# A change to a kernel

A Trainium2 kernel in raw Bass. Each change is traced through the code before it is run; then its result is given, and at the end why.

## The inputs

From the reference program:

~~~python
kernel_name = 'mk_perceiver_d1_seqx_r4_e4efa0'
~~~

The reference program's inputs, by name, type and shape:

~~~text
x: float32 [8, 64, 256]
ctx_1024: float32 [8, 1024, 256]
L0_xattn_Wq: float32 [256, 1024]
L0_xattn_Wkv: float32 [256, 2048]
L0_xattn_Wo: float32 [1024, 256]
L0_xattn_ln1_w: float32 [256]
L0_xattn_ln1_b: float32 [256]
L0_xattn_ln2_w: float32 [256]
L0_xattn_ln2_b: float32 [256]
L0_attn_norm_w: float32 [256]
L0_attn_norm_b: float32 [256]
L0_attn_W_in: float32 [256, 1024]
L0_attn_conv_w: float32 [512, 4]
L0_attn_conv_b: float32 [512]
L0_attn_x_proj_w: float32 [512, 33]
L0_attn_dt_w: float32 [512]
L0_attn_dt_b: float32 [512]
L0_attn_A_log: float32 [512, 16]
L0_attn_D: float32 [512]
L0_attn_W_out: float32 [512, 256]
L0_ffn_combine_weights: float32 [2048, 8]
L0_ffn_top_idx: int32 [512, 8]
L0_ffn_W1: float32 [8, 256, 1024]
L0_ffn_b1: float32 [8, 1024]
L0_ffn_W2: float32 [8, 1024, 256]
L0_ffn_b2: float32 [8, 256]
~~~

## The kernel

This version passes the check below. Parts that the changes do not touch are left out, as marked.

~~~python
from contextlib import ExitStack
import concourse.bass as bass
from concourse import mybir
F32 = mybir.dt.float32
F32R = mybir.dt.float32r
BF16 = mybir.dt.bfloat16
I32 = mybir.dt.int32
ALU = mybir.AluOpType
ACT = mybir.ActivationFunctionType
X = mybir.AxisListType.X
XY = mybir.AxisListType.XY
ds = bass.ds
P = 128
EPS = 1e-5
def perceiver_kernel(nc, x, ctx_in, Wq, Wkv, Wo, ln1_w, ln1_b, ln2_w, ln2_b,
                     norm_w, norm_b, W_in, conv_w, conv_b, x_proj_w, dt_w, dt_b, A_log, D_skip, W_out,
                     combine_w, top_idx, W1, b1, W2, b2, out):
    B, L, C = x.shape
    S = ctx_in.shape[1]
    INNER = Wq.shape[1]
    DH = 64
    HP = INNER // (2 * DH)
    CK = C // P
    SJ = S // P
    T = B * L
    TT = T // P
    BP = P // L
    DI = conv_w.shape[0]
    DT = DI // P
    TAPS = conv_w.shape[1]
    NS = A_log.shape[1]
    NX = x_proj_w.shape[1]
    E, _, FF = W1.shape
    FT = FF // P
    SC = top_idx.shape[0] // P
    RING = 4
    EG = E // RING
    ROUNDS = T // P
    SCALE = float(DH) ** -0.5
    GT = 4
    MISC = 8
    assert HP == MISC and C == 2 * P and P == 2 * L and SJ == 8 and TT * P == T == 512
    top = ExitStack()
    with top:
        def sem(name):
            return top.enter_context(nc.semaphore(name))
        def sb(stack, name, shape, dt=F32):
            return stack.enter_context(nc.sbuf_tensor(name, shape, dt))
        def row(v):
            return v.rearrange("(a d) -> a d", a=1)
        ident = sb(top, "ident", [P, P])
        x1 = sb(top, "x1", [P, TT, C])
        q_t = sb(top, "q_t", [P, HP, T])
        psum = top.enter_context(nc.psum_tensor("psum", [P, 8, 512], F32))
        att = ExitStack()
        ctx_nat = sb(att, "ctx_nat", [P, SJ, C])
        kvn_hi = [sb(att, "kvn_hi0", [P, SJ, C], F32R), None]
        kvn_lo = [sb(att, "kvn_lo0", [P, SJ, C], F32R), None]
        kvt_hi = [sb(att, f"kvt_hi{i}", [P, CK, S + L], F32R) for i in range(2)]
        kvt_lo = [sb(att, f"kvt_lo{i}", [P, CK, S + L], F32R) for i in range(2)]
        qk_hi = [sb(att, f"qk_hi{i}", [P, CK, HP, 2, L], F32R) for i in range(2)]
        qk_lo = [sb(att, f"qk_lo{i}", [P, CK, HP, 2, L], F32R) for i in range(2)]
        x_lat = sb(att, "x_lat", [P, TT, C])
        lat_cur = sb(att, "lat_cur", [P, C])
        cur_hi = [sb(att, f"cur_hi{i}", [P, C], F32R) for i in range(2)]
        cur_lo = [sb(att, f"cur_lo{i}", [P, C], F32R) for i in range(2)]
        latt_hi = sb(att, "latt_hi", [P, CK, T], F32R)
        latt_lo = sb(att, "latt_lo", [P, CK, T], F32R)
        q_cur = sb(att, "q_cur", [P, HP, 2, L])
        wk_t = sb(att, "wk_t", [P, HP, C])
        wv = sb(att, "wv", [P, CK, INNER])
        wo = sb(att, "wo", [P, HP, C])
        prob = [sb(att, f"prob{i}", [P, S + 2 * L]) for i in range(2)]
        y_n = sb(att, "y_n", [P, C])
        y_t = sb(att, "y_t", [P, CK, P])
# ... lines 76 to 108 left out
        used = [0]
        def part(*shape):
            size = 1
            for n in shape:
                size *= n
            view = room[:, used[0]:used[0] + size]
            used[0] += size
            return view.rearrange("p (a b) -> p a b", b=shape[-1])
        win = part(CK, 2 * DI)
        wout = part(DT, C)
        NR = 64 + NX
# ... lines 120 to 206 left out
        TWO = psum[:, 0:2, :]
        CUT = 364
        LG_A, LG_B = psum[:, 0:2, 0:CUT], psum[:, 2, 0:S + L - 2 * CUT]
        LG_OWN = psum[:, 2, S - 2 * CUT:S + L - 2 * CUT]
        TP, PV, OC, MB = [psum[:, 3, :], psum[:, 4, :]], psum[:, 5, 0:C], psum[:, 6, :], psum[:, 7, :]
        XB = (0, 1, 3, 6)
        GB = (0, 6)
        ld_xlat, ld_vec, ld_wq, ld_wk, ld_wvo, ld_ctx = (sem(n) for n in (
            "ld_xlat", "ld_vec", "ld_wq", "ld_wk", "ld_wvo", "ld_ctx"))
        ld_vec2 = sem("ld_vec2")
        ld_lat = sem("ld_lat")
        ld_mam, ld_idx, ld_comb, ld_b2, ld_out = (sem(n) for n in ("ld_mam", "ld_idx", "ld_comb", "ld_b2", "ld_out"))
        ld_e = [sem(f"ld_e{i}") for i in range(RING)]
        s_dve, s_pool, s_act = sem("s_dve"), sem("s_pool"), sem("s_act")
        s_apart, s_psc, s_lcur, m_rs, f_rs = (sem(n) for n in ("s_apart", "s_psc", "s_lcur", "m_rs", "f_rs"))
        s_id, s_pstat, s_pln, s_platt, s_pevac, s_pq, s_pqe, s_pwk, s_pwke, s_plo = (sem(n) for n in (
            "s_id", "s_pstat", "s_pln", "s_platt", "s_pevac", "s_pq", "s_pqe", "s_pwk", "s_pwke", "s_plo"))
        s_cst, s_cmv, s_cvar, s_crs, s_cnm, s_csh, s_cz, s_cw, s_cn, s_khi, s_klo, s_qcur = (sem(n) for n in (
            "s_cst", "s_cmv", "s_cvar", "s_crs", "s_cnm", "s_csh", "s_cz", "s_cw", "s_cn", "s_khi", "s_klo",
            "s_qcur"))
        s_misc, s_mhi, s_mlo = sem("s_misc"), sem("s_mhi"), sem("s_mlo")
# ... lines 228 to 230 left out
        s_own = sem("s_own")
# ... lines 232 to 245 left out
        def count(b, hp):
            return HP * b + hp + 1
        def back(b, slot, hp, n):
            if hp >= n:
                return b, slot, hp - n
            if isinstance(b, int) and b == 0:
                return None
            return b - 1, 1 - slot, hp - n + HP
        def apart(eng):
            eng.sem_inc(s_apart, 1)
        def misc_count(b, m):
            return MISC * b + m + 1
        def misc_dst(slot, m, hi):
            if m < 4:
                k, a = m // 2, m % 2
                return (qk_hi if hi else qk_lo)[slot][:, k, a * HP // 2:(a + 1) * HP // 2]\
                    .rearrange("p h a l -> p (h a l)")
            h, k = m % 4 // 2, m % 2
            return (kvt_hi if hi else kvt_lo)[slot][:, k, h * 512:(h + 1) * 512]
        first_groups = list(zip(list(range(4, MISC)) + list(range(4)), (7, 2, 0, 1, 3, 4, 5, 6)))
        def half(slot):
            return slice(slot * L, (slot + 1) * L)
        def all_steps(body, drain):
            for b in range(B):
                body(b, b % 2, b < B - 1, b // 2 - 1 if b % 2 == 0 and b > 0 else None)
            drain(B, 0, B // 2 - 1)
        def further_rounds(eng, do_round):
            eng.wait_ge(r_pos, 2)
            longest = eng.value_load(most_i[0:1, 0:1], min_val=0, max_val=T)
            with eng.If(longest > P):
                with eng.Fori(1, ROUNDS) as r:
                    do_round(r)
        block = top.enter_context(nc.Block())
        @block.sync
        def _(sp):
# ... lines 281 to 289 left out
            sp.dma_start(wv[:], wkv[:, :, INNER:2 * INNER]).then_inc(ld_wvo, 16)
            sp.dma_start(wo[:], Wo.rearrange("(h p) n -> p h n", p=P)).then_inc(ld_wvo, 16)
            sp.dma_start(x1[:], x.rearrange("(t b) l c -> (b l) t c", b=BP)).then_inc(ld_wvo, 16)
            def load_latents(b):
                for h in range(2):
                    sp.dma_start(lat_cur[half(h)], x_lat[half(b % BP), b // BP, :]).then_inc(ld_lat, 16)
            sp.wait_ge(s_pln, 1)
            load_latents(0)
            for b in range(1, B):
                sp.wait_ge(s_misc, MISC * b)
                sp.wait_ge(s_klo, b)
                sp.dma_start(ctx_nat[:], ctx_in[b].rearrange("(p j) c -> p j c", j=SJ))\
                    .then_inc(ld_ctx, 16)
                sp.wait_ge(s_lcur, 2 * b)
                load_latents(b)
            sp.wait_ge(s_qcur, 2 * B)
            sp.dma_start(win[:], W_in.rearrange("(k p) n -> p k n", p=P)).then_inc(ld_mam, 16)
            sp.dma_start(wout[:], W_out.rearrange("(k p) n -> p k n", p=P)).then_inc(ld_mam, 16)
            sp.wait_ge(m_pad, 1)
            for first in (0, 64):
                sp.dma_start(wxp[:, :, first:first + NX], x_proj_w.rearrange("(k p) n -> p k n", p=P))\
                    .then_inc(ld_mam, 16)
# ... lines 312 to 322 left out
            def load_expert(e, i):
                sp.dma_start(w1[i][:], W1[ds(e, 1)].rearrange("a (k p) n -> p (a k) n", p=P)).then_inc(ld_e[i], 16)
                sp.dma_start(w2[i][:], W2[ds(e, 1)].rearrange("a (k p) n -> p (a k) n", p=P)).then_inc(ld_e[i], 16)
            sp.wait_ge(s_woe, B // 2)
            sp.dma_start(comb[:], combine_w[0:T, :].rearrange("(t p) e -> p t e", p=P)).then_inc(ld_comb, 16)
# ... lines 328 to 341 left out
            def more_loads(r):
                for e in range(E):
                    sp.wait_ge(f_o, E * r + e - RING + 1)
                    load_expert(e, e % RING)
# ... lines 346 to 351 left out
        def _(pool):
            done = [0]
            def link(ins):
                done[0] += 1
                ins.then_inc(s_pool, 1)
                pool.wait_ge(s_pool, done[0])
# ... lines 358 to 363 left out
            link(pool.memset(mhalf[:], -0.5))
            pool.wait_ge(s_pstat, 1)
            link(pool.tensor_scalar(lvar[:], lmv[:, :, 1], 1.0 + EPS, EPS * EPS, ALU.mult, ALU.add))
            link(pool.tensor_tensor(lscale[:], lvar[:], mhalf[:, 0:TT], ALU.pow))
            link(pool.tensor_tensor(lnm[:], lmv[:, :, 0], lscale[:], ALU.mult))
            pool.tensor_scalar(lshift[:], lnm[:], -1.0, 0.0, ALU.mult, ALU.add).then_inc(s_psc, 1)
            def queries(b):
                pool.wait_ge(s_misc, MISC * (b - 1) + 4)
                apart(pool)
                pool.wait_ge(s_lcur, 2 * b)
                apart(pool)
                for h in range(2):
                    rows = slice(h * DH, (h + 1) * DH)
                    pool.tensor_copy(q_cur[rows, :, h, :], q_t[rows, :, ds(b * L, L)]).then_inc(s_qcur, 1)
                    pool.wait_ge(s_qcur, 2 * b + h + 1)
            def latents(b, slot):
                top_rows = half(0)
                pool.wait_ge(s_klo, b + 1)
                apart(pool)
                pool.wait_ge(ld_lat, 32 * (b + 1))
                pool.tensor_scalar(cur_hi[slot][:], lat_cur[:], 1.0, 0.0, ALU.mult, ALU.add).then_inc(s_lcur, 1)
                pool.wait_ge(s_lcur, 2 * b + 1)
                pool.tensor_tensor(cur_lo[slot][top_rows], lat_cur[top_rows], cur_hi[slot][top_rows].bitcast(F32),
                                   ALU.subtract).then_inc(s_lcur, 1)
            def context(b, slot):
                pool.wait_ge(s_cmv, b + 1)
                apart(pool)
                pool.tensor_scalar(cvar[:], cmv[:, :, 1], 1.0, EPS, ALU.mult, ALU.add).then_inc(s_cvar, 1)
                pool.wait_ge(s_cvar, b + 1)
                pool.tensor_tensor(crstd[:], cvar[:], mhalf[:], ALU.pow).then_inc(s_crs, 1)
                pool.wait_ge(s_crs, b + 1)
                pool.tensor_tensor(cnm[:], cmv[:, :, 0], crstd[:], ALU.mult).then_inc(s_cnm, 1)
                pool.wait_ge(s_cnm, b + 1)
                apart(pool)
                pool.tensor_scalar(cshift[:], cnm[:], -1.0, 0.0, ALU.mult, ALU.add).then_inc(s_csh, 1)
                pool.wait_ge(s_cz, b + 1)
                if isinstance(b, int) and b == 0:
                    pool.wait_ge(ld_vec, 32)
                shape = (P, SJ // 2, C)
                for h in range(2):
                    rows = ctx_nat[:, h * SJ // 2:(h + 1) * SJ // 2, :]
                    pool.tensor_tensor(rows, rows, ln1wb[:, 0:1, :].to_broadcast(shape), ALU.mult).then_inc(s_cw, 1)
                    pool.wait_ge(s_cw, 2 * b + h + 1)
                    pool.tensor_tensor(rows, rows, ln1wb[:, 1:2, :].to_broadcast(shape), ALU.add).then_inc(s_cn, 1)
                pool.wait_ge(s_cn, 2 * b + 2)
                if not (isinstance(b, int) and b < 2):
                    pool.wait_ge(s_pv, HP * (b - 1))
                apart(pool)
                pool.tensor_scalar(kvn_hi[slot][:], ctx_nat[:], 1.0, 0.0, ALU.mult, ALU.add).then_inc(s_khi, 1)
                pool.wait_ge(s_khi, b + 1)
                pool.tensor_tensor(kvn_lo[slot][:], ctx_nat[:], kvn_hi[slot][:].bitcast(F32), ALU.subtract)\
                    .then_inc(s_klo, 1)
            context(0, 0)
            pool.wait_ge(s_pln, 1)
            latents(0, 0)
            pool.wait_ge(s_misc, MISC)
            def body(b, slot, more, pair):
                if more:
                    queries(b + 1)
                    context(b + 1, 1 - slot)
                    latents(b + 1, 1 - slot)
                    pool.wait_ge(s_lcur, 2 * (b + 2))
            all_steps(body, lambda b, slot, pair: None)
            link(pool.memset(wxp[:, :, NX:64], 0.0))
            pool.sem_inc(m_pad, 1)
# ... lines 429 to 467 left out
        def _(dve):
            done = [0]
            def link(ins):
                done[0] += 1
                ins.then_inc(s_dve, 1)
                dve.wait_ge(s_dve, done[0])
            def stats(src, st, mv, j_n):
                for j in range(j_n):
                    last = dve.bn_stats(st[:, j, :], src[:, j, :])
                link(last)
                for j in range(j_n):
                    last = dve.bn_aggr(mv[:, j, :], st[:, j, :])
                return last
            def ctx_stats(b, part):
                if part == 0:
                    dve.wait_ge(ld_ctx, 16 * (b + 1))
                for j in range(part * SJ // 2, (part + 1) * SJ // 2):
                    last = dve.bn_stats(cstat[:, j, :], ctx_nat[:, j, :])
                if part == 1:
                    last.then_inc(s_cst, 1)
                    dve.wait_ge(s_cst, b + 1)
                    apart(dve)
                    for j in range(SJ):
                        last = dve.bn_aggr(cmv[:, j, :], cstat[:, j, :])
                    last.then_inc(s_cmv, 1)
            def misc_lo(b, slot, m, turn=None, where=MB):
                dve.wait_ge(s_mhi, misc_count(b, m if turn is None else turn))
                dve.tensor_tensor(misc_dst(slot, m, False), where,
                                  misc_dst(slot, m, True).bitcast(F32), ALU.subtract).then_inc(s_mlo, 1)
            def ctx_scale(b):
                dve.wait_ge(s_csh, b + 1)
                for j in range(SJ):
                    last = dve.tensor_scalar(ctx_nat[:, j, :], ctx_nat[:, j, :], crstd[:, j:j + 1],
                                             cshift[:, j:j + 1], ALU.mult, ALU.add)
                last.then_inc(s_cz, 1)
# ... lines 503 to 515 left out
            ctx_scale(0)
            dve.wait_ge(s_pevac, 2)
            dve.tensor_tensor(latt_lo[:], TWO, latt_hi[:].bitcast(F32), ALU.subtract).then_inc(s_plo, 1)
            for n, (m, bank) in enumerate(first_groups):
                misc_lo(0, 0, m, n, psum[:, bank, :])
            def tail_lo(part, now):
                b, slot, hp = now
                u = hp % 2
                high, low, where, t0, t1 = {"A": (s_hA, s_lA, TP[0], 0, 4), "B": (s_hB, s_lB, TP[1], 4, 8),
                                            "C": (s_hC, s_lC, TP[0], 8, 9)}[part]
                dve.wait_ge(high, count(b, hp))
                if part == "C":
                    dve.tensor_tensor(pt_hi[u][half(1), SJ, :], where[half(1), 0:P],
                                      pt_hi[u][half(1), SJ, :].bitcast(F32), ALU.subtract).then_inc(low, 1)
                    return
                dve.tensor_tensor(pt_lo[u][:, t0:t1, :], where.rearrange("p (t m) -> p t m", m=P),
                                  pt_hi[u][:, t0:t1, :].bitcast(F32), ALU.subtract).then_inc(low, 1)
            def step(b, slot, hp, live, more, pair):
                p1, p3 = back(b, slot, hp, 1), back(b, slot, hp, 3)
                if live:
                    dve.wait_ge(s_lg, count(b, hp))
                    dve.tensor_reduce(rowmax[slot][:, hp, 0:1], LG_A, XY, ALU.max)
                    dve.tensor_reduce(rowmax[slot][:, hp, 1:2], LG_B, X, ALU.max).then_inc(s_mx, 1)
                    dve.wait_ge(s_mx, count(b, hp))
                    apart(dve)
                    dve.tensor_scalar(nbias[slot][:, hp:hp + 1], rowmax[slot][:, hp, 0:1], rowmax[slot][:, hp, 1:2],
                                      -SCALE, ALU.max, ALU.mult).then_inc(s_nb, 1)
                if p1:
                    tail_lo("A", p1)
                    tail_lo("B", p1)
                    b1_, sl1, hp1 = p1
                    dve.wait_ge(s_exp, count(b1_, hp1))
                    dve.tensor_reduce(den[sl1][:, hp1:hp1 + 1], den_part[sl1][:, hp1, :], X, ALU.add)\
                        .then_inc(s_den, 1)
                    dve.wait_ge(s_den, count(b1_, hp1))
                    dve.reciprocal(rden[sl1][:, hp1:hp1 + 1], den[sl1][:, hp1:hp1 + 1]).then_inc(s_rd, 1)
                if p3:
                    dve.wait_ge(s_yt, count(p3[0], p3[2]))
                    dve.tensor_copy(y_t[:], OC[:, 0:C].rearrange("p (k m) -> p k m", k=CK)).then_inc(s_yte, 1)
                if slot == 0 and hp == 3 and pair is not None:
                    dve.wait_ge(s_wo, pair + 1)
                    dve.tensor_tensor(x1[:, ds(pair, 1), :], x1[:, ds(pair, 1), :], MB[:, 0:C].unsqueeze(1),
                                      ALU.add).then_inc(s_woe, 1)
                if more and hp == MISC - 1:
                    misc_lo(b + 1, 1 - slot, hp)
                if p1:
                    tail_lo("C", p1)
                if more and hp < MISC - 1:
                    if hp < 2:
                        ctx_stats(b + 1, hp)
                    misc_lo(b + 1, 1 - slot, hp)
                    if hp == 2:
                        ctx_scale(b + 1)
            def body(b, slot, more, pair):
                for hp in range(HP):
                    step(b, slot, hp, True, more, pair)
            def drain(b, slot, pair):
                step(b, slot, 0, False, False, pair)
                for hp in (1, 2, 3):
                    p3 = back(b, slot, hp, 3)
                    if p3[0] is not b:
                        dve.wait_ge(s_yt, count(p3[0], p3[2]))
                        dve.tensor_copy(y_t[:], OC[:, 0:C].rearrange("p (k m) -> p k m", k=CK)).then_inc(s_yte, 1)
                    if hp == 3:
                        dve.wait_ge(s_wo, pair + 1)
                        dve.tensor_tensor(x1[:, ds(pair, 1), :], x1[:, ds(pair, 1), :], MB[:, 0:C].unsqueeze(1),
                                          ALU.add).then_inc(s_woe, 1)
# ... lines 583 to 589 left out
            dve.tensor_copy(place_f[:], index[:, 1, :])
            dve.tensor_copy(tile_f[:], index[:, 2, :]).then_inc(r_idx, 1)
            stats(x1, tstat, tmv, TT).then_inc(m_stat, 1)
            dve.wait_ge(m_rs, 1)
# ... lines 594 to 621 left out
            counts = psum[:, 7, 0:TT * E].rearrange("p (e t) -> p t e", t=TT)
            dve.tensor_scalar(valid[:], counts, 1.0, None, ALU.min).then_inc(r_val, 1)
            dve.wait_ge(ld_comb, 32)
            dve.tensor_tensor(coef[:], counts, comb[:], ALU.mult).then_inc(r_val, 1)
            def picks(r):
                if not isinstance(r, int):
                    dve.wait_ge(f_cs, r)
                    dve.wait_ge(f_gat, EG * CK * r)
                    apart(dve)
                    dve.tensor_scalar(slot_of[:], slot_of[:], -float(P), None, ALU.add).then_inc(f_shift, 1)
                    dve.wait_ge(f_shift, r)
                    apart(dve)
                dve.tensor_tensor(pick[:].rearrange("p t e s -> p (t e) s"),
                                  iota_f[:].unsqueeze(1).to_broadcast((P, TT * E, P)),
                                  slot_of[:].rearrange("p t e -> p (t e)").unsqueeze(2).to_broadcast((P, TT * E, P)),
                                  ALU.is_equal).then_inc(f_pick, 1)
# ... lines 638 to 641 left out
            link(dve.tensor_tensor(slot_of[:], psum[:, 7, 64:64 + TT * E].rearrange("p (t e) -> p t e", e=E),
                                   valid[:], ALU.mult))
            dve.tensor_scalar(slot_of[:], slot_of[:], 1.0, None, ALU.subtract).then_inc(r_pos, 1)
            link(dve.tensor_reduce(most[:], psum[:, 7, 128:128 + E], X, ALU.max))
            dve.tensor_copy(most_i[:], most[:]).then_inc(r_pos, 1)
# ... lines 647 to 729 left out
            def next_round(r):
                picks(r)
                expert_round(r)
# ... lines 733 to 738 left out
        def _(act):
# ... lines 740 to 743 left out
            act.wait_ge(s_platt, 1)
            act.activation(latt[:], TWO, ACT.Copy).then_inc(s_pevac, 1)
            act.activation(latt_hi[:], TWO, ACT.Copy).then_inc(s_pevac, 1)
            for t in range(HP):
                act.wait_ge(s_pq, t + 1)
                act.activation(q_t[:, t, :], psum[:, 5 + t % 2, :], ACT.Copy).then_inc(s_pqe, 1)
            act.wait_ge(s_pqe, HP)
            act.wait_ge(s_id, 1)
            for h in range(2):
                rows = slice(h * DH, (h + 1) * DH)
                act.activation(q_cur[rows, :, h, :], q_t[rows, :, 0:L], ACT.Copy).then_inc(s_qcur, 1)
            def misc_hi(b, slot, m, turn=None, where=MB):
                act.wait_ge(s_misc, misc_count(b, m if turn is None else turn))
                act.activation(misc_dst(slot, m, True), where, ACT.Copy).then_inc(s_mhi, 1)
            def own_rows(b, slot):
                for src, dst in ((latt_hi, kvt_hi), (latt_lo, kvt_lo)):
                    act.activation(dst[slot][:, :, S:], src[:, :, ds(b * L, L)].bitcast(F32), ACT.Copy)\
                        .then_inc(s_own, 1)
            for n, (m, bank) in enumerate(first_groups):
                misc_hi(0, 0, m, n, psum[:, bank, :])
            act.wait_ge(s_pevac, 2)
            act.wait_ge(s_plo, 1)
            own_rows(0, 0)
            def tail_hi(part, now):
                b, slot, hp = now
                u = hp % 2
                turned, high, where, t0, t1 = {"A": (s_tA, s_hA, TP[0], 0, 4), "B": (s_tB, s_hB, TP[1], 4, 8),
                                               "C": (s_tC, s_hC, TP[0], 8, 9)}[part]
                act.wait_ge(turned, count(b, hp))
                act.activation(pt_hi[u][:, t0:t1, :],
                               where[:, 0:(t1 - t0) * P].rearrange("p (t m) -> p t m", m=P), ACT.Copy)\
                    .then_inc(high, 1)
            def mean_value(now):
                b, slot, hp = now
                act.wait_ge(s_pv, count(b, hp))
                act.wait_ge(s_rd, count(b, hp))
                before = back(b, slot, hp, 1)
                if before:
                    act.wait_ge(s_yt, count(before[0], before[2]))
                act.activation(y_n[:], PV, ACT.Copy, scale=rden[slot][:, hp:hp + 1]).then_inc(s_y, 1)
            def keep_out(now, pair):
                b, slot, hp = now
                act.wait_ge(s_o, count(b, hp))
                if slot == 0 and pair is not None:
                    act.wait_ge(s_wo, pair + 1)
                act.activation(o_t[:, hp, slot * L:(slot + 1) * L], OC[:, C:C + L], ACT.Copy).then_inc(s_oe, 1)
            def step(b, slot, hp, live, more, pair):
                p1, p2, p3 = (back(b, slot, hp, n) for n in (1, 2, 3))
                if p3:
                    mean_value(p3)
                if p1:
                    if p3:
                        act.wait_ge(s_pv, count(p3[0], p3[2]))
                    tail_hi("A", p1)
                    tail_hi("B", p1)
                if live:
                    act.wait_ge(s_nb, count(b, hp))
                    if p2:
                        act.wait_ge(s_tC, count(p2[0], p2[2]))
                    act.activation(prob[hp % 2][:, 0:2 * CUT].rearrange("p (a n) -> p a n", n=CUT), LG_A, ACT.Exp,
                                   bias=nbias[slot][:, hp:hp + 1], scale=SCALE,
                                   accum_out=den_part[slot][:, hp, 0:1])
                    act.activation(prob[hp % 2][:, 2 * CUT:S + L], LG_B, ACT.Exp, bias=nbias[slot][:, hp:hp + 1],
                                   scale=SCALE, accum_out=den_part[slot][:, hp, 1:2])
                    act.activation(prob[hp % 2][:, S + L:], LG_OWN, ACT.Exp, bias=nbias[slot][:, hp:hp + 1],
                                   scale=SCALE).then_inc(s_exp, 1)
                if more and hp == MISC - 1:
                    misc_hi(b + 1, 1 - slot, hp)
                    own_rows(b + 1, 1 - slot)
                if p1:
                    tail_hi("C", p1)
                if p3:
                    keep_out(p3, pair if hp >= 3 else None)
                if more and hp < MISC - 1:
                    misc_hi(b + 1, 1 - slot, hp)
            def body(b, slot, more, pair):
                for hp in range(HP):
                    step(b, slot, hp, True, more, pair)
            def drain(b, slot, pair):
                step(b, slot, 0, False, False, None)
                for hp in (1, 2):
                    p3 = back(b, slot, hp, 3)
                    mean_value(p3)
                    keep_out(p3, None)
# ... lines 828 to 861 left out
            def b_row(n):
                act.wait_ge(m_b, n + 1)
                if n == 2:
                    act.wait_ge(m_drv0, 1)
                elif n > 2:
                    act.wait_ge(m_drv, n - 2)
                act.activation(bmat[n % 2][:], psum[:, 4, :], ACT.Copy).then_inc(m_bs, 1)
# ... lines 869 to 871 left out
            for n in range(NS):
# ... lines 873 to 885 left out
                if 0 <= job < E:
                    act.wait_ge(f_turn, job + 1)
                    act.activation(pick_t[:, job, :], psum[:, 7, :], ACT.Copy).then_inc(f_turned, 1)
                elif job == E:
                    act.wait_ge(f_ct, 1)
# ... lines 891 to 901 left out
            def turned(r, side):
                for e in range(side * RING, (side + 1) * RING):
                    act.wait_ge(f_turn, E * r + e + 1)
                    act.activation(pick_t[:, e, :], psum[:, 4 + e % RING, :], ACT.Copy).then_inc(f_turned, 1)
# ... lines 906 to 926 left out
            def next_round(r):
                turned(r, 0)
                turned(r, 1)
                expert_round(r)
            further_rounds(act, next_round)
        @block.tensor
        def _(pe):
# ... lines 934 to 947 left out
            last.then_inc(s_platt, 1)
            pe.wait_ge(s_pevac, 1)
            pe.wait_ge(ld_wq, 16)
            for t in range(HP):
                if t >= 2:
                    pe.wait_ge(s_pqe, t - 1)
                for k in range(CK):
                    last = pe.matmul(psum[:, 5 + t % 2, :], wq_sb[:, k, t * P:(t + 1) * P], latt[:, k, :],
                                     start=(k == 0), stop=(k == CK - 1))
                last.then_inc(s_pq, 1)
            def misc(b, slot, m, after=None, where=MB):
                if after is not None:
                    pe.wait_ge(s_woe, after)
                if not (isinstance(b, int) and b == 0):
                    pe.wait_ge(s_mlo, misc_count(b, m) - 1)
                if m < 4:
                    k, a = m // 2, m % 2
                    if m == 0:
                        pe.wait_ge(s_qcur, 2 * b + 2)
                    for n in range(HP // 2):
                        hp = a * HP // 2 + n
                        last = pe.matmul(where[:, n * P:(n + 1) * P], wk_t[:, hp, k * P:(k + 1) * P],
                                         q_cur[:, hp].rearrange("p a l -> p (a l)"), start=True, stop=True)
                else:
                    h, k = m % 4 // 2, m % 2
                    if k == 0:
                        pe.wait_ge(s_cn, 2 * b + h + 1)
                    for j in range(4):
                        last = pe.transpose(where[:, j * P:(j + 1) * P], ctx_nat[:, 4 * h + j, k * P:(k + 1) * P],
                                            ident[:])
                last.then_inc(s_misc, 1)
            pe.wait_ge(s_pwke, HP // 2)
            for n, (m, bank) in enumerate(first_groups):
                if n == 2:
                    pe.wait_ge(s_plo, 1)
                if bank == 5:
                    pe.wait_ge(s_pqe, HP)
                misc(0, 0, m, where=psum[:, bank, :])
            def logits(b, slot, hp):
                for k in range(CK):
                    for q, x_ in ((qk_hi, kvt_hi), (qk_hi, kvt_lo), (qk_lo, kvt_hi)):
                        w = q[slot][:, k, hp].rearrange("p a l -> p (a l)")
                        first, final = k == 0 and q is qk_hi and x_ is kvt_hi, k == CK - 1 and q is qk_lo
                        for n in range(3):
                            x0, x1_ = n * CUT, min((n + 1) * CUT, S + L)
                            last = pe.matmul(psum[:, n, 0:x1_ - x0], w, x_[slot][:, k, x0:x1_],
                                             start=first, stop=final)
                last.then_inc(s_lg, 1)
            def turn(now, part):
                b, slot, hp = now
                if part == "C":
                    pe.wait_ge(s_lA, count(b, hp))
                    apart(pe)
                    last = pe.transpose(TP[0][:, 0:P], prob[hp % 2][:, S:S + 2 * L], ident[:])
                    last.then_inc(s_tC, 1)
                    return
                before = back(b, slot, hp, 1)
                if before:
                    pe.wait_ge(s_lC, count(before[0], before[2]))
                for n, done in ((0, s_tA), (1, s_tB)):
                    for j in range(4):
                        last = pe.transpose(TP[n][:, j * P:(j + 1) * P],
                                            prob[hp % 2][:, (4 * n + j) * P:(4 * n + j + 1) * P], ident[:])
                    last.then_inc(done, 1)
            def times_rows(now):
                b, slot, hp = now
                pe.wait_ge(s_lC, count(b, hp))
                if hp == 0:
                    pe.wait_ge(s_klo, b + 1)
                    pe.wait_ge(s_lcur, 2 * b + 2)
                before = back(b, slot, hp, 1)
                if before:
                    pe.wait_ge(s_y, count(before[0], before[2]))
                u = hp % 2
                for j in range(SJ):
                    for w, x_ in ((pt_hi, kvn_hi), (pt_hi, kvn_lo), (pt_lo, kvn_hi)):
                        pe.matmul(PV, w[u][:, j, :], x_[slot][:, j, :],
                                  start=(j == 0 and w is pt_hi and x_ is kvn_hi), stop=False)
                pe.matmul(PV, pt_hi[u][:, SJ, :], cur_hi[slot][:], start=False, stop=False)
                last = pe.matmul(PV, pt_hi[u][:, SJ, :], cur_lo[slot][:], start=False, stop=True)
                last.then_inc(s_pv, 1)
            def turn_value(now):
                b, slot, hp = now
                pe.wait_ge(s_y, count(b, hp))
                before = back(b, slot, hp, 1)
                if before:
                    pe.wait_ge(s_oe, count(before[0], before[2]))
                for k in range(CK):
                    last = pe.transpose(OC[:, k * P:(k + 1) * P], y_n[:, k * P:(k + 1) * P], ident[:])
                last.then_inc(s_yt, 1)
            def head_out(now):
                b, slot, hp = now
                pe.wait_ge(s_yte, count(b, hp))
                for k in range(CK):
                    for h in range(2):
                        last = pe.matmul(OC[h * DH:(h + 1) * DH, C:C + L],
                                         wv[:, k, (2 * hp + h) * DH:(2 * hp + h + 1) * DH],
                                         y_t[:, k, h * L:(h + 1) * L], start=(k == 0), stop=(k == CK - 1))
                last.then_inc(s_o, 1)
            def out_proj(pair, seen, first=0, final=HP):
                pe.wait_ge(s_oe, HP * (2 * pair + 1) + final)
                pe.wait_ge(s_mlo, seen)
                for hp in range(first, final):
                    last = pe.matmul(MB[:, 0:C], o_t[:, hp, :], wo[:, hp, :], start=(hp == 0), stop=(hp == HP - 1))
                if final == HP:
                    last.then_inc(s_wo, 1)
            def step(b, slot, hp, live, more, pair):
                p1, p2, p3 = (back(b, slot, hp, n) for n in (1, 2, 3))
                if live:
                    if hp == 0:
                        pe.wait_ge(s_mlo, MISC * (b + 1))
                        pe.wait_ge(s_own, 2 * (b + 1))
                    if p1:
                        pe.wait_ge(s_exp, count(p1[0], p1[2]))
                    logits(b, slot, hp)
                if p1:
                    if not live:
                        pe.wait_ge(s_exp, count(p1[0], p1[2]))
                    turn(p1, "AB")
                if p3:
                    turn_value(p3)
                if slot == 0 and hp == 3 and pair is not None:
                    out_proj(pair, misc_count(b + 1, hp) - 1)
                if more and hp == MISC - 1:
                    misc(b + 1, 1 - slot, hp)
                if p2:
                    times_rows(p2)
                if p1:
                    turn(p1, "C")
                if p3:
                    head_out(p3)
                if more and hp < MISC - 1:
                    misc(b + 1, 1 - slot, hp, pair + 1 if slot == 0 and hp == 3 and pair is not None else None)
            def body(b, slot, more, pair):
                for hp in range(HP):
                    step(b, slot, hp, True, more, pair)
            def drain(b, slot, pair):
                step(b, slot, 0, False, False, None)
                turn_value(back(b, slot, 1, 3))
                times_rows(back(b, slot, 1, 2))
                head_out(back(b, slot, 1, 3))
                out_proj(pair, MISC * B, 0, HP - 2)
                turn_value(back(b, slot, 2, 3))
                head_out(back(b, slot, 2, 3))
                out_proj(pair, MISC * B, HP - 2, HP)
# ... lines 1093 to 1101 left out
            def in_proj(t):
                if t >= 4:
                    pe.wait_ge(m_xze, t - 3)
                for k in range(CK):
                    last = pe.matmul(psum[:, XB[t % 4], :], win[:, k, t * P:(t + 1) * P], xn_t[:, k, :],
                                     start=(k == 0), stop=(k == CK - 1))
                last.then_inc(m_xz, 1)
# ... lines 1109 to 1118 left out
            def list_slots():
                pe.wait_ge(r_val, 2)
                upto = psum[:, 7, 64:64 + TT * E].rearrange("p (t e) -> p t e", e=E)
                pe.matmul(upto, upto_ones[:], valid[:], start=True, stop=False)
                for t in range(TT - 1):
                    pe.matmul(upto[:, t + 1:, :], ones[:], valid[:, t:t + 1, :].to_broadcast((P, TT - 1 - t, E)),
                              start=False, stop=(t == TT - 2))
                for t in range(TT):
                    last = pe.matmul(psum[:, 7, 128:128 + E], ones[:], valid[:, t, :], start=(t == 0),
                                     stop=(t == TT - 1))
                last.then_inc(r_pre, 1)
# ... lines 1130 to 1136 left out
            def spread(where, r):
                same = pair_r[:, r:r + 1].to_broadcast((NR, P))
                return pe.matmul(where, same, dbc[:], start=True, stop=True)
# ... lines 1140 to 1146 left out
            def spread_in(n):
                if n >= 1:
                    pe.wait_ge(m_bs, n)
                spread(psum[:, 4, :], 1 + n).then_inc(m_b, 1)
            def spread_out(n):
                if n >= 2:
                    pe.wait_ge(m_rd, n - 1)
                spread(psum[:, 5 + n % 2, :], 1 + NS + n).then_inc(m_c, 1)
            def turn_pick(e, bank):
                for t in range(TT):
                    last = pe.transpose(psum[:, bank, t * P:(t + 1) * P], pick[:, t, e, :].bitcast(F32), ident[:])
                last.then_inc(f_turn, 1)
# ... lines 1159 to 1165 left out
            for n in range(NS):
# ... lines 1167 to 1179 left out
                if 0 <= job < E:
# ... lines 1181 to 1183 left out
                    else:
                        pe.wait_ge(f_turned, job)
                    turn_pick(job, 7)
                elif job == E:
# ... lines 1188 to 1198 left out
            def turn_picks(r, side):
                for e in range(side * RING, (side + 1) * RING):
                    if side == 1:
                        pe.wait_ge(f_turned, E * r + e - RING + 1)
                    turn_pick(e, 4 + e % RING)
# ... lines 1204 to 1213 left out
            def slot_weights(r):
                pe.wait_ge(f_hl, 1)
                if not isinstance(r, int):
                    pe.wait_ge(f_turned, E * r + RING + 1)
                for e in range(E):
                    for t in range(TT):
                        last = pe.matmul(psum[:, 4, 2 * e:2 * e + 2], pick[:, t, e, :], coef_hl[:, t, e, :],
                                         start=(t == 0), stop=(t == TT - 1))
                last.then_inc(f_cs, 1)
# ... lines 1223 to 1234 left out
                def to_tokens(q, i):
                    pe.wait_ge(f_ol, E * r + RING * q + i + 1)
                    if i == 0:
                        pe.wait_ge(f_gate, CK * EG * (r + 1))
                        pe.wait_ge(f_sce, CK * (EG * r + q + 1))
                    for k in range(CK):
                        for part in (o_hi, o_lo):
                            last = pe.matmul(psum[:, 6 + k, :], part[:, k * P:(k + 1) * P],
                                             pick_t[:, RING * q + i, :],
                                             start=(i == 0 and part is o_hi), stop=(i == RING - 1 and part is o_lo))
                    return last
# ... lines 1246 to 1272 left out
            def next_round(r):
                pe.wait_ge(f_pick, r + 1)
                pe.wait_ge(f_sce, CK * (EG * r + 1))
                turn_picks(r, 0)
                turn_picks(r, 1)
                slot_weights(r)
                expert_round(r)
# ... lines 1280 to 1285 left out
_INS = ['x', 'ctx_1024', 'L0_xattn_Wq', 'L0_xattn_Wkv', 'L0_xattn_Wo', 'L0_xattn_ln1_w', 'L0_xattn_ln1_b',
# ... lines 1287 to 1290 left out
_OUTS = [((8, 64, 256), 'float32')]
def kernel(**inputs):
# ... lines 1293 to 1298 left out
    for name in _INS:
        a = _np.ascontiguousarray(inputs[name])
        arrays[f"in_{name}_dram"] = a
        args.append(nc.dram_tensor(f"in_{name}_dram", a.shape, _mybir.dt.from_np(a.dtype), kind="ExternalInput").ap())
    for i, (shape, dtype) in enumerate(_OUTS):
        dt = _mybir.dt.from_np(_np.dtype(dtype))
        args.append(nc.dram_tensor(f"out_{i}_dram", shape, dt, kind="ExternalOutput").ap())
# ... lines 1306 to 1310 left out
~~~

## The check

Each version is built for the chip and then run in the instruction-level simulator with its race detector on. The run must end, and the outputs must be finite and agree with the reference within bounds. A version can fail by a data race, a semaphore race, a deadlock, NaN or inf, wrong values, a read of memory that it has not written, or a refusal by the build. The simulator fills memory that was never written with NaN and refuses most reads of bytes that still belong to an earlier tile. The race detector takes semaphore waits and drains, with what follows from them, as order. Queue order serves between TensorE's matmuls and transposes, except in the row-tile case below; on another engine it does not order a compute instruction's write after an earlier compute instruction's read, whatever the distance. It also counts as data races, when nothing orders them, two engines on one PSUM bank and 32-partition quadrant, reads included; two matmuls from different row tiles of one tiling mode into one bank and quadrant; and two Pool instructions in which different Q7 cores both read or both write the same 16 partitions, the cores being counted from each operand's start partition. A wait on an engine's compute instruction covers its earlier compute instructions. Most reads of SBUF or PSUM bytes last written under another tensor's name are refused, padding included.

## Change 1, to the kernel above

~~~diff
--- before.py
+++ after.py
@@ -39,6 +39,7 @@
     SCALE = float(DH) ** -0.5
     GT = 4
     MISC = 8
+    TURNS = (4, 0, 2, 5, 6, 7, 1, 3)
     assert HP == MISC and C == 2 * P and P == 2 * L and SJ == 8 and TT * P == T == 512
     top = ExitStack()
     with top:
@@ -48,6 +49,8 @@
             return stack.enter_context(nc.sbuf_tensor(name, shape, dt))
         def row(v):
             return v.rearrange("(a d) -> a d", a=1)
+        q_keep = nc.dram_tensor("q_keep", [P, HP, T], F32, kind="Internal").ap()
+        latt_keep = nc.dram_tensor("latt_keep", [P, 2, CK, T], F32, kind="Internal").ap()
         ident = sb(top, "ident", [P, P])
         x1 = sb(top, "x1", [P, TT, C])
         q_t = sb(top, "q_t", [P, HP, T])
@@ -58,14 +61,15 @@
         kvn_lo = [sb(att, "kvn_lo0", [P, SJ, C], F32R), None]
         kvt_hi = [sb(att, f"kvt_hi{i}", [P, CK, S + L], F32R) for i in range(2)]
         kvt_lo = [sb(att, f"kvt_lo{i}", [P, CK, S + L], F32R) for i in range(2)]
-        qk_hi = [sb(att, f"qk_hi{i}", [P, CK, HP, 2, L], F32R) for i in range(2)]
-        qk_lo = [sb(att, f"qk_lo{i}", [P, CK, HP, 2, L], F32R) for i in range(2)]
+        qk_hi = sb(att, "qk_hi", [P, CK, HP, 2, L], F32R)
+        qk_lo = sb(att, "qk_lo", [P, CK, HP, 2, L], F32R)
         x_lat = sb(att, "x_lat", [P, TT, C])
         lat_cur = sb(att, "lat_cur", [P, C])
         cur_hi = [sb(att, f"cur_hi{i}", [P, C], F32R) for i in range(2)]
         cur_lo = [sb(att, f"cur_lo{i}", [P, C], F32R) for i in range(2)]
         latt_hi = sb(att, "latt_hi", [P, CK, T], F32R)
         latt_lo = sb(att, "latt_lo", [P, CK, T], F32R)
+        sb(att, "rest_of_att", [P, 16 * C])
         q_cur = sb(att, "q_cur", [P, HP, 2, L])
         wk_t = sb(att, "wk_t", [P, HP, C])
         wv = sb(att, "wv", [P, CK, INNER])
@@ -215,6 +219,7 @@
             "ld_xlat", "ld_vec", "ld_wq", "ld_wk", "ld_wvo", "ld_ctx"))
         ld_vec2 = sem("ld_vec2")
         ld_lat = sem("ld_lat")
+        st_keep, ld_q, ld_own = sem("st_keep"), sem("ld_q"), sem("ld_own")
         ld_mam, ld_idx, ld_comb, ld_b2, ld_out = (sem(n) for n in ("ld_mam", "ld_idx", "ld_comb", "ld_b2", "ld_out"))
         ld_e = [sem(f"ld_e{i}") for i in range(RING)]
         s_dve, s_pool, s_act = sem("s_dve"), sem("s_pool"), sem("s_act")
@@ -254,11 +259,15 @@
         def apart(eng):
             eng.sem_inc(s_apart, 1)
         def misc_count(b, m):
-            return MISC * b + m + 1
+            return MISC * b + TURNS.index(m) + 1
+        def misc_of(b, hp, more):
+            if hp < 2:
+                return (b, TURNS[MISC - 2 + hp]) if b > 0 else None
+            return (b + 1, TURNS[hp - 2]) if more else None
         def misc_dst(slot, m, hi):
             if m < 4:
                 k, a = m // 2, m % 2
-                return (qk_hi if hi else qk_lo)[slot][:, k, a * HP // 2:(a + 1) * HP // 2]\
+                return (qk_hi if hi else qk_lo)[:, k, a * HP // 2:(a + 1) * HP // 2]\
                     .rearrange("p h a l -> p (h a l)")
             h, k = m % 4 // 2, m % 2
             return (kvt_hi if hi else kvt_lo)[slot][:, k, h * 512:(h + 1) * 512]
@@ -293,16 +302,36 @@
             def load_latents(b):
                 for h in range(2):
                     sp.dma_start(lat_cur[half(h)], x_lat[half(b % BP), b // BP, :]).then_inc(ld_lat, 16)
+            def load_own(b):
+                for part, dst in enumerate((kvt_hi, kvt_lo)):
+                    sp.dma_start(dst[b % 2][:, :, S:].bitcast(F32), latt_keep[:, part, :, b * L:(b + 1) * L]).then_inc(ld_own, 16)
+            def load_queries(b):
+                for h in range(2):
+                    rows = slice(h * DH, (h + 1) * DH)
+                    sp.dma_start(q_cur[rows, :, h, :], q_keep[rows, :, b * L:(b + 1) * L]).then_inc(ld_q, 16)
             sp.wait_ge(s_pln, 1)
             load_latents(0)
+            sp.wait_ge(s_pevac, 2)
+            sp.dma_start(latt_keep[:, 0], latt_hi[:].bitcast(F32)).then_inc(st_keep, 16)
+            sp.wait_ge(s_plo, 1)
+            sp.dma_start(latt_keep[:, 1], latt_lo[:].bitcast(F32)).then_inc(st_keep, 16)
+            sp.wait_ge(s_pqe, HP)
+            sp.dma_start(q_keep, q_t[:]).then_inc(st_keep, 16)
             for b in range(1, B):
-                sp.wait_ge(s_misc, MISC * b)
+                sp.wait_ge(s_misc, misc_count(b - 1, 7) if b > 1 else MISC)
                 sp.wait_ge(s_klo, b)
                 sp.dma_start(ctx_nat[:], ctx_in[b].rearrange("(p j) c -> p j c", j=SJ))\
                     .then_inc(ld_ctx, 16)
                 sp.wait_ge(s_lcur, 2 * b)
                 load_latents(b)
-            sp.wait_ge(s_qcur, 2 * B)
+                if b == 1:
+                    sp.wait_ge(st_keep, 48)
+                if b >= 2:
+                    sp.wait_ge(s_lg, HP * (b - 1))
+                load_own(b)
+                sp.wait_ge(s_misc, misc_count(b - 1, 3))
+                load_queries(b)
+            sp.wait_ge(s_misc, MISC * B)
             sp.dma_start(win[:], W_in.rearrange("(k p) n -> p k n", p=P)).then_inc(ld_mam, 16)
             sp.dma_start(wout[:], W_out.rearrange("(k p) n -> p k n", p=P)).then_inc(ld_mam, 16)
             sp.wait_ge(m_pad, 1)
@@ -367,15 +396,6 @@
             link(pool.tensor_tensor(lscale[:], lvar[:], mhalf[:, 0:TT], ALU.pow))
             link(pool.tensor_tensor(lnm[:], lmv[:, :, 0], lscale[:], ALU.mult))
             pool.tensor_scalar(lshift[:], lnm[:], -1.0, 0.0, ALU.mult, ALU.add).then_inc(s_psc, 1)
-            def queries(b):
-                pool.wait_ge(s_misc, MISC * (b - 1) + 4)
-                apart(pool)
-                pool.wait_ge(s_lcur, 2 * b)
-                apart(pool)
-                for h in range(2):
-                    rows = slice(h * DH, (h + 1) * DH)
-                    pool.tensor_copy(q_cur[rows, :, h, :], q_t[rows, :, ds(b * L, L)]).then_inc(s_qcur, 1)
-                    pool.wait_ge(s_qcur, 2 * b + h + 1)
             def latents(b, slot):
                 top_rows = half(0)
                 pool.wait_ge(s_klo, b + 1)
@@ -419,7 +439,6 @@
             pool.wait_ge(s_misc, MISC)
             def body(b, slot, more, pair):
                 if more:
-                    queries(b + 1)
                     context(b + 1, 1 - slot)
                     latents(b + 1, 1 - slot)
                     pool.wait_ge(s_lcur, 2 * (b + 2))
@@ -532,6 +551,8 @@
                                   pt_hi[u][:, t0:t1, :].bitcast(F32), ALU.subtract).then_inc(low, 1)
             def step(b, slot, hp, live, more, pair):
                 p1, p3 = back(b, slot, hp, 1), back(b, slot, hp, 3)
+                if more and hp == 0:
+                    ctx_stats(b + 1, 0)
                 if live:
                     dve.wait_ge(s_lg, count(b, hp))
                     dve.tensor_reduce(rowmax[slot][:, hp, 0:1], LG_A, XY, ALU.max)
@@ -556,16 +577,17 @@
                     dve.wait_ge(s_wo, pair + 1)
                     dve.tensor_tensor(x1[:, ds(pair, 1), :], x1[:, ds(pair, 1), :], MB[:, 0:C].unsqueeze(1),
                                       ALU.add).then_inc(s_woe, 1)
-                if more and hp == MISC - 1:
-                    misc_lo(b + 1, 1 - slot, hp)
+                job = misc_of(b, hp, more)
+                if job and hp == MISC - 1:
+                    misc_lo(job[0], job[0] % 2, job[1])
                 if p1:
                     tail_lo("C", p1)
-                if more and hp < MISC - 1:
-                    if hp < 2:
-                        ctx_stats(b + 1, hp)
-                    misc_lo(b + 1, 1 - slot, hp)
-                    if hp == 2:
-                        ctx_scale(b + 1)
+                if more and hp == 0:
+                    ctx_stats(b + 1, 1)
+                if job and hp < MISC - 1:
+                    misc_lo(job[0], job[0] % 2, job[1])
+                if more and hp == 1:
+                    ctx_scale(b + 1)
             def body(b, slot, more, pair):
                 for hp in range(HP):
                     step(b, slot, hp, True, more, pair)
@@ -808,14 +830,14 @@
                     act.activation(prob[hp % 2][:, S + L:], LG_OWN, ACT.Exp, bias=nbias[slot][:, hp:hp + 1],
                                    scale=SCALE).then_inc(s_exp, 1)
                 if more and hp == MISC - 1:
-                    misc_hi(b + 1, 1 - slot, hp)
-                    own_rows(b + 1, 1 - slot)
+                    misc_hi(b + 1, 1 - slot, TURNS[hp - 2])
                 if p1:
                     tail_hi("C", p1)
                 if p3:
                     keep_out(p3, pair if hp >= 3 else None)
-                if more and hp < MISC - 1:
-                    misc_hi(b + 1, 1 - slot, hp)
+                job = misc_of(b, hp, more)
+                if job and hp < MISC - 1:
+                    misc_hi(job[0], job[0] % 2, job[1])
             def body(b, slot, more, pair):
                 for hp in range(HP):
                     step(b, slot, hp, True, more, pair)
@@ -958,12 +980,15 @@
             def misc(b, slot, m, after=None, where=MB):
                 if after is not None:
                     pe.wait_ge(s_woe, after)
-                if not (isinstance(b, int) and b == 0):
+                if b > 0:
                     pe.wait_ge(s_mlo, misc_count(b, m) - 1)
                 if m < 4:
                     k, a = m // 2, m % 2
                     if m == 0:
-                        pe.wait_ge(s_qcur, 2 * b + 2)
+                        if b == 0:
+                            pe.wait_ge(s_qcur, 2)
+                        else:
+                            pe.wait_ge(ld_q, 32 * b)
                     for n in range(HP // 2):
                         hp = a * HP // 2 + n
                         last = pe.matmul(where[:, n * P:(n + 1) * P], wk_t[:, hp, k * P:(k + 1) * P],
@@ -986,7 +1011,7 @@
             def logits(b, slot, hp):
                 for k in range(CK):
                     for q, x_ in ((qk_hi, kvt_hi), (qk_hi, kvt_lo), (qk_lo, kvt_hi)):
-                        w = q[slot][:, k, hp].rearrange("p a l -> p (a l)")
+                        w = q[:, k, hp].rearrange("p a l -> p (a l)")
                         first, final = k == 0 and q is qk_hi and x_ is kvt_hi, k == CK - 1 and q is qk_lo
                         for n in range(3):
                             x0, x1_ = n * CUT, min((n + 1) * CUT, S + L)
@@ -1055,8 +1080,13 @@
                 p1, p2, p3 = (back(b, slot, hp, n) for n in (1, 2, 3))
                 if live:
                     if hp == 0:
-                        pe.wait_ge(s_mlo, MISC * (b + 1))
-                        pe.wait_ge(s_own, 2 * (b + 1))
+                        pe.wait_ge(s_mlo, misc_count(b, 7) if b > 0 else MISC)
+                        if b == 0:
+                            pe.wait_ge(s_own, 2)
+                        else:
+                            pe.wait_ge(ld_own, 32 * b)
+                    if hp == HP // 2:
+                        pe.wait_ge(s_mlo, misc_count(b, 3))
                     if p1:
                         pe.wait_ge(s_exp, count(p1[0], p1[2]))
                     logits(b, slot, hp)
@@ -1066,18 +1096,19 @@
                     turn(p1, "AB")
                 if p3:
                     turn_value(p3)
+                job = misc_of(b, hp, more)
                 if slot == 0 and hp == 3 and pair is not None:
-                    out_proj(pair, misc_count(b + 1, hp) - 1)
-                if more and hp == MISC - 1:
-                    misc(b + 1, 1 - slot, hp)
+                    out_proj(pair, misc_count(*job) - 1)
+                if job and hp == MISC - 1:
+                    misc(job[0], job[0] % 2, job[1])
                 if p2:
                     times_rows(p2)
                 if p1:
                     turn(p1, "C")
                 if p3:
                     head_out(p3)
-                if more and hp < MISC - 1:
-                    misc(b + 1, 1 - slot, hp, pair + 1 if slot == 0 and hp == 3 and pair is not None else None)
+                if job and hp < MISC - 1:
+                    misc(job[0], job[0] % 2, job[1], pair + 1 if slot == 0 and hp == 3 and pair is not None else None)
             def body(b, slot, more, pair):
                 for hp in range(HP):
                     step(b, slot, hp, True, more, pair)
~~~

### Trace

1. The hunks, in order.
 - `TURNS = (4, 0, 2, 5, 6, 7, 1, 3)` is the new order of the eight misc jobs.
 - DRAM scratch `q_keep` and `latt_keep` are added.
 - `qk_hi`/`qk_lo` become single buffers, and the pad `rest_of_att` is added.
 - Semaphores `st_keep`, `ld_q` and `ld_own` are added.
 - `misc_count` goes through `TURNS.index`. `misc_of` is new, and `misc_dst` loses its slot for qk.
 - SP: stores to the scratch, `load_own`, `load_queries`, new waits.
 - Pool: `queries` is removed.
 - DVE: `ctx_stats` and `ctx_scale` move, and misc jobs come from `misc_of`.
 - ACT: `own_rows(b + 1)` is dropped, and misc jobs come from `misc_of`.
 - PE: `misc`, `logits` and `step` waits change, and misc jobs come from `misc_of`.

2. Space. One qk buffer holds 2*8*2*64 = 2048 floats. Two are removed, 4096 floats, and `rest_of_att` adds 16*256 = 4096. The total is unchanged. Tensors from `x_lat` to `latt_lo` move down 16 KiB; `q_cur` and later ones stay put.

3. The first groups still pass `turn=n` into `misc_count`. Does the permuted count break them? For n = 0..7 it gives 2, 7, 3, 8, 1, 4, 5, 6, where n+1 is needed. ACT waits for 2 (needs 1), then 7 (needs 2); n=2 follows the wait for 7, and n=3 waits for 8, which covers the rest. DVE on `s_mhi` behaves alike. PE skips the `s_mlo` wait at b=0, so these stricter waits hold up nobody. Both counts end at 8.

4. Middle trip, b=1, PE. Step hp=0 runs `misc_of(1,0,True)` = (1,1), count 15; hp=1 gives (1,3), count 16. Then hp=2..7 give (2,4), (2,0), (2,2), (2,5), (2,6), (2,7), counts 17..22. Each waits on `s_mlo` for one less, which is the previous turn's value. At (2,0) `s_mlo >= misc_count(2,7)` = 22 covers all of kvt and qk heads 0-3; at hp=4 the wait is for 24, covering heads 4-7.

5. Is the single qk buffer overwritten too early? Heads 0-3 for b+1 come from m=0 at hp=3 and m=2 at hp=4. ACT writes after `s_misc`, raised by a PE job issued behind `logits(b,3)`; a wait on it covers PE's earlier instructions. Heads 4-7 are rewritten by the jobs in (b+1,0) and (b+1,1), behind `logits(b,7)`. No early overwrite.

6. `q_cur`. `load_queries(b)` waits for `misc_count(b-1,3)` = 8b, the last reader. PE's m=0 at (b-1,3) waits `ld_q >= 32*b`, which is two DMAs of 16 for each b. The scratch reads follow `st_keep >= 48`, which is exactly three stores. The next queries load needs `misc(b,3)`, behind the `ld_q` wait.

7. Waits removed with `queries`: `s_misc`, `s_lcur` and `s_qcur` on Pool. `cur_hi[slot]` is still guarded by `s_pv >= HP*(b-1)` inside `context`. The final `s_lcur` wait of each body remains. Any later write to `q_t`'s bytes by Pool follows `ld_lat >= 96`, whose loads SP issues after its `st_keep` wait. Where `room` lies is left out.

8. Context order. DVE now does `ctx_stats(b + 1, 0)` before the logits of (b,0), waiting `ld_ctx >= 16*(b+2)`. SP's load of b+1 needs `s_misc >= 8b+6` (PE step (b-1,7)) and `s_klo >= b+1`; that Pool work needs at most `s_pv >= 8*(b-1)`, from PE step (b-1,1), and `s_cz >= b+1`, from DVE step (b-1,1). All of that precedes DVE's (b,0), so there is no cycle. `cstat` is rewritten only after DVE has waited `s_csh`, which follows Pool's wait on `s_cmv`. `ctx_scale` at hp=1 lets Pool raise `s_cn` for m=4 at hp=2.

9. `ld_own`. PE at (b,0) waits `ld_own >= 32*b`. Is the load for b+1 held behind that wait? SP needs `s_misc >= 8b+6`, `s_klo >= b+1`, `s_lcur >= 2b+2` and `s_lg >= 8b`; all can be met by PE step (b-1,7), before PE's wait. The load for b+1 can therefore be in flight at PE's wait for load b, on one semaphore. The Trainium skill (DMA: Bandwidth & Descriptors) warns that two DMAs in flight sharing a semaphore can satisfy a count early. In practice load b is issued about a batch earlier, so this is a possible semaphore race and not a certain wrong landing.

10. `load_own` writes `kvt` through `.bitcast(F32)`. The skill says an HWDGE DMA cannot cast and that a float32r destination always casts, so the bitcast avoids the cast. The source bytes were already rounded. Whether the builder accepts a DMA as producer of an F32R matmul operand is not stated.

11. MB with `out_proj` at slot 0, hp=3: the job is (b+1,0), so `seen` = 8(b+1)+1, the turn run at hp=2. That value is reached. Then `misc` waits `s_woe`. Consistent.

12. Last trip, b=7, more=False. `misc_of(7,0,False)` = (7,1), count 63; hp=1 gives (7,3), count 64. Steps hp=2..7 give None. `s_misc`, `s_mhi` and `s_mlo` all end at 64, and SP's `s_misc >= 64` is met.

13. Drain. `all_steps` calls `drain(B, 0, B // 2 - 1)`, with b=8. PE's drain calls `step(b, slot, 0, False, False, None)`. Does the misc part stay quiet there? The old code gated it on `more`. Now `job = misc_of(b, hp, more)` stands outside `live`, and for hp<2 `misc_of` returns `(b, TURNS[MISC - 2 + hp]) if b > 0 else None` without looking at `more`. So the job is (8, TURNS[6]) = (8,1), a ninth batch that does not exist.

14. Following it: `if job and hp < MISC - 1` is true at hp=0, so `misc(8, 0, 1)` is issued. With b>0 it does `pe.wait_ge(s_mlo, misc_count(8, 1) - 1)`, where misc_count = 64+6+1 = 71, so the wait is for 70. `s_mlo` stands at 64.

15. Can anything raise it? DVE's drain step has the same job: `misc_lo(8, 0, 1)` waits `s_mhi >= 71`. ACT's `misc_hi(8, 0, 1)` waits `s_misc >= 71`. `s_misc` rises only at the end of PE's `misc`, which is blocked. The closed wait is PE on DVE, DVE on ACT, ACT on PE, each seven or six short. PE never reaches `turn_value`, `out_proj(pair, ...)` or the later phase, so the last `s_woe` never comes and SP stays at `s_woe >= B // 2`. The ring holds whatever the left-out phases contain.

16. Weighing. The drain deadlock is certain on every schedule. The shared `ld_own` semaphore is a possible race earlier in the run and is the main rival, since a strict detector could name it first. The F32R producer question is open. The forecast is a hang in the attention drain.

Verdict before the run: it deadlocks (chance of passing: 3 in 100).

### Result

The version deadlocked.

~~~text
DeadlockException: Deadlock detected!
simulate(): machine quiescent with 39 timeline(s) still parked — deadlock:
  core 0 I-172: parked on SemWait { wait: SyncWait { sync_type: semaphore, id: 176, ant_name: Some("s_woe"), wait_mode: sem_ge_imm, wait_value: Some(4), wait_reg: None }, receive_overhead_ns: 0 }
  core 0 I-2179: parked on SemWait { wait: SyncWait { sync_type: semaphore, id: 151, ant_name: Some("s_mhi"), wait_mode: sem_ge_imm, wait_value: Some(71), wait_reg: None }, receive_overhead_ns: 7 }
  core 0 I-3927: parked on SemWait { wait: SyncWait { sync_type: semaphore, id: 150, ant_name: Some("s_misc"), wait_mode: sem_ge_imm, wait_value: Some(71), wait_reg: None }, receive_overhead_ns: 8 }
  core 0 I-537: parked on SemWait { wait: SyncWait { sync_type: semaphore, id: 176, ant_name: Some("s_woe"), wait_mode: sem_ge_imm, wait_value: Some(4), wait_reg: None }, receive_overhead_ns: 35 }
[cut]
~~~

## Trying a fix

Steps 13 to 15 found it: `s_mhi` and `s_misc` parked at 71 are the drain's job (8, 1); `s_woe` at 4 follows; PE's line is likely cut. `misc_of` must stop at B, which mends all engines. Step 9's `ld_own` overlap is taken out too, by one more `s_lg`.

~~~diff
--- before.py
+++ after.py
@@ -263,5 +263,5 @@
         def misc_of(b, hp, more):
             if hp < 2:
-                return (b, TURNS[MISC - 2 + hp]) if b > 0 else None
+                return (b, TURNS[MISC - 2 + hp]) if 0 < b < B else None
             return (b + 1, TURNS[hp - 2]) if more else None
         def misc_dst(slot, m, hi):
@@ -328,5 +328,5 @@
                     sp.wait_ge(st_keep, 48)
                 if b >= 2:
-                    sp.wait_ge(s_lg, HP * (b - 1))
+                    sp.wait_ge(s_lg, HP * (b - 1) + 1)
                 load_own(b)
                 sp.wait_ge(s_misc, misc_count(b - 1, 3))
~~~

With b = 8 the drain gets no job, while (7, 1) and (7, 3) stay and the counts end at 64. The stricter `s_lg` count puts load b after PE's wait for load b - 1; `logits(b - 1, 0)` needs nothing that SP issues later, so no cycle arises. The main risk is a fault in the later phases that the hang hid, since `room` and its users are left out. Chance of passing: 77 in 100.

The patched version passed the check.

The run confirms that without the job at b = 8 the drain ends and the values hold; the patched version was not run on a chip. The first hunk cures the hang and keeps all of the change. The run does not show whether the check asks for the `s_lg` hunk; the ordering rule does not. It gives up the overlap of load b with the wait and the first logits of batch b - 1. No other printed job lacks its bound.

## Why change 1 failed

A `wait_ge` needs enough increments that do not themselves depend on it; the rule comes from the code and the message. The earlier kernel gated every such job with `more`, which is False in the drain; `misc_of` gates only its second branch on it. A chip would hang too, since the same counts are never reached (not run).

The trace in hindsight. Steps 13 to 15 decided it.

The hang came without a race report, though all the `ld_own` loads and PE's waits for them had run before the drain; the patched version puts the load behind the wait, so its pass alone does not tell whether the check would have objected. For the failing version on a chip, the skill's warning does not bear on these loads, since load b has landed before load b + 1 is issued (not run).

The pass settles step 10 for build and simulator: the bitcast load into the F32R tensors is accepted. Step 7 left the place of `room` open, and step 15 left the later phases unseen; the check now ran through both without a fault.

To carry over. When per-step jobs are shifted so that some belong to the current batch instead of the next, evaluate the new job function at the drain's arguments as well as in the body. Compare each wait it yields with the final semaphore count.
